# Build the block-diagonal key operand on GpSimd from a plain key tile and a block mask, and reorder the Vector and Scalar steps of each attention unit

A Trainium2 kernel in raw Bass, reviewed for correctness before it was run.

## The reference

~~~python
import numpy as np
import jax
import jax.numpy as jnp
def _softmax(x, axis=-1):
    return jax.nn.softmax(x, axis=axis)
def _gelu(x):
    return jax.nn.gelu(x, approximate=True)
def _silu(x):
    return jax.nn.silu(x)
def _sigmoid(x):
    return jax.nn.sigmoid(x)
def _layernorm(x, axis=-1, eps=1e-05):
    m = jnp.mean(x, axis=axis, keepdims=True)
    v = jnp.var(x, axis=axis, keepdims=True)
    return (x - m) / jnp.sqrt(v + eps)
def _scatter_add(tgt, idx, src, axis=0):
    return tgt.at[idx].add(src)
def _segment_sum(src, seg, n):
    return jax.ops.segment_sum(src, seg, n)
kernel_name = 'mk_seq_preln_d1_jaxref_r8_38cda3'
def setup_inputs(seed: int=0):
    np.random.seed(seed)
    _w = jnp.asarray
    def _L0_attn_setup():
        import jax, jax.numpy as jnp
        import numpy as np
        HEADS, D_MODEL, D_V = (16, 128, 64)
        D_K = D_MODEL // HEADS
        key = jax.random.key(seed)
        k1, k2, k3, k4, k5 = jax.random.split(key, 5)
        B, T = (2, 256)
        s = 1.0 / np.sqrt(D_MODEL)
        return {'x': jax.random.normal(k1, (B, T, D_MODEL), dtype=jnp.float32), 'Wq': jax.random.normal(k2, (D_MODEL, HEADS * D_K), dtype=jnp.float32) * s, 'Wk': jax.random.normal(k3, (D_MODEL, HEADS * D_K), dtype=jnp.float32) * s, 'Wv': jax.random.normal(k4, (D_MODEL, HEADS * D_V), dtype=jnp.float32) * s, 'Wo': jax.random.normal(k5, (HEADS * D_V, D_MODEL), dtype=jnp.float32) * (1.0 / np.sqrt(HEADS * D_V))}
    _L0_attn_in = _L0_attn_setup()
    def _L0_ffn_setup():
        import jax, jax.numpy as jnp
        import numpy as np
        NUM_EXPERTS = 8
        EXPERT_CAPACITY = 2.0
        key = jax.random.key(seed)
        k1, k2, k3, k4 = jax.random.split(key, 4)
        B, T, C, H, E = (4, 512, 128, 512, NUM_EXPERTS)
        x = jax.random.normal(k1, (B, T, C), jnp.float32)
        gate_w = jax.random.normal(k2, (C, E), jnp.float32) * 0.02
        w1 = jax.random.normal(k3, (E, C, H), jnp.float32) * 0.02
        w2 = jax.random.normal(k4, (E, H, C), jnp.float32) * 0.02
        return {'x': x, 'gate_w': gate_w, 'w1': w1, 'w2': w2}
    _L0_ffn_in = _L0_ffn_setup()
    _d = {'L0_attn_x': _L0_attn_in['x'], 'L0_attn_Wq': _L0_attn_in['Wq'], 'L0_attn_Wk': _L0_attn_in['Wk'], 'L0_attn_Wv': _L0_attn_in['Wv'], 'L0_attn_Wo': _L0_attn_in['Wo'], 'L0_ffn_gate_w': _L0_ffn_in['gate_w'], 'L0_ffn_w1': _L0_ffn_in['w1'], 'L0_ffn_w2': _L0_ffn_in['w2']}
    _x0 = _d['L0_attn_x']
    _d['L0_attn_x'] = jax.random.normal(jax.random.fold_in(jax.random.key(seed), 1), (16, 256, 128), dtype=_x0.dtype)
    del _x0
    return _d
def reference(L0_attn_x, L0_attn_Wq, L0_attn_Wk, L0_attn_Wv, L0_attn_Wo, L0_ffn_gate_w, L0_ffn_w1, L0_ffn_w2):
    def _L0_attn_ref(x, Wq, Wk, Wv, Wo):
        import jax, jax.numpy as jnp
        import numpy as np
        HEADS, D_MODEL, D_V = (16, 128, 64)
        D_K = D_MODEL // HEADS
        B, T, _ = x.shape
        scale = jnp.asarray(np.sqrt(D_K), x.dtype)
        q = (x @ Wq).reshape(B, T, HEADS, D_K).transpose(0, 2, 1, 3)
        k = (x @ Wk).reshape(B, T, HEADS, D_K).transpose(0, 2, 1, 3)
        v = (x @ Wv).reshape(B, T, HEADS, D_V).transpose(0, 2, 1, 3)
        scores = jnp.einsum('bhqd,bhkd->bhqk', q, k) / scale
        causal = jnp.triu(jnp.ones((T, T), dtype=bool), k=1)
        scores = jnp.where(causal, jnp.asarray(-jnp.inf, scores.dtype), scores)
        attn = jax.nn.softmax(scores, axis=-1)
        ctx = jnp.einsum('bhqk,bhkd->bhqd', attn, v)
        out = ctx.transpose(0, 2, 1, 3).reshape(B, T, HEADS * D_V)
        return out @ Wo
    def _L0_ffn_ref(x, gate_w, w1, w2):
        import jax, jax.numpy as jnp
        import numpy as np
        NUM_EXPERTS = 8
        EXPERT_CAPACITY = 2.0
        B, T, C = x.shape
        E = gate_w.shape[1]
        cap = int(EXPERT_CAPACITY * T / E)
        scores = jnp.einsum('BTC,CE->BTE', x, gate_w)
        probs = jax.nn.softmax(scores, axis=-1)
        probs_et = jnp.transpose(probs, (0, 2, 1))
        top_p, top_idx = jax.lax.top_k(probs_et, cap)
        xin = jnp.take_along_axis(x[:, None, :, :], top_idx[..., None], axis=2)
        h = jax.nn.gelu(jnp.einsum('BElC,ECH->BElH', xin, w1), approximate=False)
        y = jnp.einsum('BElH,EHC->BElC', h, w2)
        y = y * top_p[..., None]
        b_idx = jnp.arange(B)[:, None, None]
        out = jnp.zeros((B, T, C), x.dtype).at[b_idx, top_idx].add(y)
        return out
    x = L0_attn_x
    x = x + _L0_attn_ref(_layernorm(x, axis=-1), L0_attn_Wq, L0_attn_Wk, L0_attn_Wv, L0_attn_Wo)
    x = x + _L0_ffn_ref(_layernorm(x, axis=-1), L0_ffn_gate_w, L0_ffn_w1, L0_ffn_w2)
    return x
_drawn_inputs = setup_inputs
def setup_inputs(seed=0):
    import zlib
    import numpy as np
    out = dict(_drawn_inputs(seed))
    spreads = {}
    factors = {'L0_ffn_gate_w': 5.358, 'L0_ffn_w1': 4.79, 'L0_ffn_w2': 4.711}
    for name, (base, spread) in spreads.items():
        noise = np.random.default_rng([zlib.crc32(name.encode()), seed]).standard_normal(out[name].shape)
        drawn = base * np.exp(spread * noise) if base else spread * noise
        out[name] = jnp.asarray(drawn.astype(out[name].dtype))
    for name, factor in factors.items():
        out[name] = (out[name] * factor).astype(out[name].dtype)
    return out
~~~

## The kernel before

This version passed the check below.

Parts that the change does not touch are left out, as marked.

~~~python
import numpy as np
import concourse.bass as bass
from concourse import mybir
from contextlib import ExitStack
F32 = mybir.dt.float32
F32R = mybir.dt.float32r
BF16 = mybir.dt.bfloat16
ALU = mybir.AluOpType
ACT = mybir.ActivationFunctionType
AX = mybir.AxisListType
P = 128
B, T, D = 16, 256, 128
TB = T // P
H, DK, DV = 16, 8, 64
HG = 4
G = H // HG
ROWS = P // HG
UNITS = B * G
E, FF = 8, 512
CAP = 2 * T // E
HC = FF // P
EPS = 1e-5
MASKED = -1e30
RING = 2
def has(index, n):
    return not isinstance(index, int) or 0 <= index < n
def await_count(engine, sem, count):
    if not isinstance(count, int) or count > 0:
        engine.wait_ge(sem, count)
def bcast(ap, axis, n):
    ap = ap.unsqueeze(axis)
    shape = list(ap.shape)
    shape[axis] = n
    return ap.broadcast_to(shape)
def f32(ap):
    return ap.bitcast(F32)
def block_kernel(nc, x, w_q, w_k, w_v, w_o, gate_w, w1, w2, out):
    x_tiles = x.rearrange("b (t p) d -> p (b t) d", p=P)
    out_tiles = out.rearrange("b (t p) d -> p (b t) d", p=P)
    with ExitStack() as ctx:
        def sb(name, shape, dt=F32, scope=ctx):
            return scope.enter_context(nc.sbuf_tensor(name, shape, dt))
        def sem(name, scope=ctx):
            return scope.enter_context(nc.semaphore(name))
# ... lines 45 to 56 left out
def attention(nc, x_tiles, w_q, w_k, w_v, w_o, gate_w, w1, w2,
              x_all, xg_hi, xg_lo, gate_logit, ident, w1_raw, w2_sb, experts_loaded):
    with ExitStack() as ctx:
        def sb(name, shape, dt=F32):
            return ctx.enter_context(nc.sbuf_tensor(name, shape, dt))
        def ps(name, shape):
            return ctx.enter_context(nc.psum_tensor(name, shape, F32))
        def sem(name):
            return ctx.enter_context(nc.semaphore(name))
        wqk_raw = sb("wqk_raw", [P, 2, H * DK])
        wv_raw = sb("wv_raw", [P, H * DV])
        wqk_hi = sb("wqk_hi", [P, 2, H, 4, DK], F32R)
        wqk_lo = sb("wqk_lo", [P, 2, H, 4, DK], F32R)
        wv_hi = sb("wv_hi", [P, H * DV], F32R)
        wv_lo = sb("wv_lo", [P, H * DV], F32R)
        wo_sb = sb("wo_sb", [P, H * DV // P, D])
        gate_sb = sb("gate_sb", [P, E])
        ident_bf = sb("ident_bf", [P, P], BF16)
        causal = sb("causal", [P, P], BF16)
        neg_half = sb("neg_half", [P, TB])
        eps_sb = sb("eps_sb", [P, TB])
        low_row = sb("low_row", [P, 2, HG, 4, DK])
        low_diag = sb("low_diag", [P, 2, P])
        minus_low = sb("minus_low", [P, 2])
        holds_wait = sb("holds_wait", [P, 1])
        bn6 = sb("bn6", [P, TB, 6])
        mv1 = sb("mv1", [P, TB, 2])
        var1 = sb("var1", [P, TB])
        rstd1 = sb("rstd1", [P, TB])
        xn1 = sb("xn1", [P, TB, D])
        bn6b = sb("bn6b", [P, TB, 6])
        mv2 = sb("mv2", [P, TB, 2])
        var2 = sb("var2", [P, TB])
        rstd2 = sb("rstd2", [P, TB])
        xn2 = sb("xn2", [P, TB, D])
        xn2T = sb("xn2T", [P, T])
        xT_hi = [sb(f"xT_hi{r}", [P, T], F32R) for r in range(RING)]
        xT_lo = [sb(f"xT_lo{r}", [P, T], F32R) for r in range(RING)]
        v_sb = [sb(f"v_sb{r}", [P, TB, H * DV]) for r in range(RING)]
        ctxT = [sb(f"ctxT{r}", [P, H * DV // P, T]) for r in range(RING)]
        qk_hi = [sb(f"qk_hi{r}", [P, 2, T], F32R) for r in range(RING)]
        qT = [sb(f"qT{r}", [P, T], F32R) for r in range(RING)]
        k_diag = [sb(f"k_diag{r}", [P, HG, T], F32R) for r in range(RING)]
        neg_max = sb("neg_max", [P, RING, 2, HG])
        sums = sb("sums", [P, RING, 2, HG])
        inv = sb("inv", [P, RING, 2, HG])
        prob = [sb(f"prob{r}", [P, HG * 3 * P]) for r in range(RING)]
        probn = [sb(f"probn{r}", [P, HG * 3 * P]) for r in range(RING)]
        probT = [sb(f"probT{r}", [P, HG * 3 * P]) for r in range(RING)]
        s0_ps = ps("s0_ps", [P, HG, P])
        s1_ps = ps("s1_ps", [P, HG, T])
        t_ps = [ps(f"t_ps{r}", [P, 512]) for r in range(RING)]
        ctx_ps = ps("ctx_ps", [P, 2, T])
        misc_ps = [ps(f"misc_ps{r}", [P, 512]) for r in range(RING)]
        x_loaded = [sem(f"x_loaded{i}") for i in range(4)]
        wqk_loaded = sem("wqk_loaded")
        wv_loaded = sem("wv_loaded")
        wo_loaded = sem("wo_loaded")
        consts = sem("consts")
        consts2 = sem("consts2")
        low_rows = sem("low_rows")
        low_diags = sem("low_diags")
        lows_ready = sem("lows_ready")
        diag_zero = sem("diag_zero")
        w_hi = sem("w_hi")
        w_lo = sem("w_lo")
        bn1_done = sem("bn1_done")
        stats1 = sem("stats1")
        var1_done = sem("var1_done")
        rstd1_done = sem("rstd1_done")
        xn1_ready = sem("xn1_ready")
        xT_done = sem("xT_done")
        xT_hi_done = sem("xT_hi_done")
        xT_ready = sem("xT_ready")
        qk_done = sem("qk_done")
        qk_hi_done = sem("qk_hi_done")
        qk_ready = sem("qk_ready")
        v_done = sem("v_done")
        v_ready = sem("v_ready")
        s0_done = sem("s0_done")
        s1_done = sem("s1_done")
        max0 = sem("max0")
        max1 = sem("max1")
        exp0 = sem("exp0")
        exp1 = sem("exp1")
        inv0 = sem("inv0")
        inv1 = sem("inv1")
        normed = sem("normed")
        t_done = sem("t_done")
        t_act = sem("t_act")
# ... lines 147 to 162 left out
        XPART = B // 4
# ... lines 164 to 173 left out
        def _(sp):
# ... lines 175 to 179 left out
            sp.dma_start(gate_sb[:, :], gate_w).then_inc(wo_loaded, 16)
            for i in range(1, 4):
                part = slice(i * XPART * TB, (i + 1) * XPART * TB)
                sp.dma_start(x_all[:, part, :], x_tiles[:, part, :]).then_inc(x_loaded[i], 16)
            sp.dma_start(w1_raw[:, :, :], w1.rearrange("e c h -> c e h")).then_inc(experts_loaded, 16)
            sp.dma_start(w2_sb[:, :, :, :], w2.rearrange("e (k p) c -> p e k c", p=P)).then_inc(experts_loaded, 16)
        @block.gpsimd
        def _(pool):
            nc.gpsimd.memset(ident[:, :], 0.0).then_inc(consts, 1)
            nc.gpsimd.memset(ident_bf[:, :], 0.0).then_inc(consts, 1)
            nc.gpsimd.memset(causal[:, :], 0.0).then_inc(consts, 1)
            nc.gpsimd.memset(neg_half[:, :], -0.5)
            nc.gpsimd.memset(eps_sb[:, :], EPS).then_inc(consts, 1)
            pool.wait_ge(consts, 4)
            for m in (ident, ident_bf):
                nc.gpsimd.affine_select(out=m[:, :], in_=m[:, :], compare_op=ALU.not_equal, fill=1.0, base=0,
                                        pattern=[[-1, P]], channel_multiplier=1).then_inc(consts2, 1)
            nc.gpsimd.affine_select(out=causal[:, :], in_=causal[:, :], compare_op=ALU.is_ge, fill=MASKED,
                                    base=0, pattern=[[-1, P]], channel_multiplier=1).then_inc(consts2, 1)
            def batch(b, par):
                for j in range(G):
                    u, r = b * G + j, j % RING
                    if has(u, UNITS):
                        pool.wait_ge(inv0, u + 1)
                        await_count(pool, t_done, (u - 1) * 3)
                        nc.gpsimd.tensor_tensor(
                            probn[r][:, 0:HG * P].rearrange("p (i k) -> p i k", i=HG),
                            prob[r][:, 0:HG * P].rearrange("p (i k) -> p i k", i=HG),
                            bcast(inv[:, r, 0, :], 2, P), ALU.mult).then_inc(normed, 1)
                    if j == 3 and has(b + 2, B):
                        pool.wait_ge(stats1, b + 3)
                        nc.gpsimd.tensor_tensor(var1[:, :], mv1[:, :, 1], eps_sb[:, :], ALU.add).then_inc(var1_done, 1)
                        pool.wait_ge(var1_done, b + 3)
                        nc.gpsimd.tensor_tensor(rstd1[:, :], var1[:, :], neg_half[:, :], ALU.pow).then_inc(rstd1_done, 1)
                    if j == 0 and has(b - 2, B):
                        pool.wait_ge(stats2, b - 1)
                        nc.gpsimd.tensor_tensor(var2[:, :], mv2[:, :, 1], eps_sb[:, :], ALU.add).then_inc(var2_done, 1)
                        pool.wait_ge(var2_done, b - 1)
                        nc.gpsimd.tensor_tensor(rstd2[:, :], var2[:, :], neg_half[:, :], ALU.pow).then_inc(rstd2_done, 1)
                    if has(u, UNITS):
                        pool.wait_ge(inv1, u + 1)
                        nc.gpsimd.tensor_tensor(
                            probn[r][:, HG * P:].rearrange("p (i k) -> p i k", i=HG),
                            prob[r][:, HG * P:].rearrange("p (i k) -> p i k", i=HG),
                            bcast(inv[:, r, 1, :], 2, T), ALU.mult).then_inc(normed, 1)
            batches(pool, batch)
        @block.scalar
        def _(act):
            act.wait_ge(wqk_loaded, 32)
            for w in range(2):
                nc.scalar.activation(wqk_hi[:, w, :, :, :],
                                     bcast(wqk_raw[:, w, :].rearrange("p (h d) -> p h d", h=H), 2, 4),
                                     ACT.Copy, scale=(DK ** -0.5 if w == 0 else 1.0)).then_inc(w_hi, 1)
            act.wait_ge(wv_loaded, 16)
            nc.scalar.activation(wv_hi[:, :], wv_raw[:, :], ACT.Copy).then_inc(w_hi, 1)
            def exps(r, block_, scores, keys, first, done):
                for i in range(HG):
                    last = nc.scalar.activation(
                        prob[r][:, first + i * keys:first + (i + 1) * keys], scores[:, i, :], ACT.Exp,
                        bias=neg_max[:, r, block_, i:i + 1], accum_out=sums[:, r, block_, i:i + 1])
                last.then_inc(done, 1)
            def batch(b, par):
                for j in range(G):
                    u = b * G + j
                    r1, r2, rm = (j + 1) % RING, j % RING, (j + 1) % RING
                    if has(u + 2, UNITS):
                        act.wait_ge(qk_done, u + 3)
                        await_count(act, qk_ready, u + 1)
                        nc.scalar.activation(qk_hi[r2][:, :, :],
                                             misc_ps[(3 * j) % 2][:, :].rearrange("p (a t) -> p a t", a=2),
                                             ACT.Copy).then_inc(qk_hi_done, 1)
                    if has(u + 1, UNITS):
                        act.wait_ge(max0, u + 2)
                        await_count(act, normed, u * 2)
                        exps(r1, 0, s0_ps, P, 0, exp0)
                    if has(u - 1, UNITS):
                        act.wait_ge(t_done, (u - 1) * 3 + 1)
                        await_count(act, ctx_done, u - 2)
                        nc.scalar.activation(probT[rm][:, 0:512], t_ps[rm][:, :], ACT.Copy).then_inc(t_act, 1)
                    if j == 1 and has(b + 1, B):
                        act.wait_ge(xT_done, b + 2)
                        nc.scalar.activation(xT_hi[1 - par][:, :], misc_ps[(3 * j + 1) % 2][:, 0:T],
                                             ACT.Copy).then_inc(xT_hi_done, 1)
                    if has(u + 2, UNITS):
                        w, q = u + 2, (j + 2) % G
                        vb = par if j < 2 else 1 - par
                        act.wait_ge(v_done, w + 1)
                        await_count(act, ctx_done, w - q - G)
                        nc.scalar.activation(v_sb[vb][:, q % 2, (q // 2) * 512:(q // 2 + 1) * 512],
                                             misc_ps[(3 * j) % 2][:, :], ACT.Copy).then_inc(v_ready, 1)
                    if has(u + 1, UNITS):
                        act.wait_ge(max1, u + 2)
                        exps(r1, 1, s1_ps, T, HG * P, exp1)
                    if has(u - 1, UNITS):
                        act.wait_ge(t_done, (u - 1) * 3 + 2)
                        nc.scalar.activation(probT[rm][:, 512:1024], t_ps[1 - rm][:, :], ACT.Copy).then_inc(t_act, 1)
                    if j == 2 and has(b - 2, B):
                        act.wait_ge(xn2_ready, b - 1)
                        nc.scalar.activation(xg_hi[:, bass.ds((b - 2) * TB, TB), :], xn2[:, :, :],
                                             ACT.Copy).then_inc(xg_hi_done, 1)
            batches(act, batch)
        @block.vector
        def _(dve):
            nc.vector.memset(low_row[:, :, :, :, :], 0.0).then_inc(low_rows, 1)
            dve.wait_ge(low_rows, 1)
            nc.vector.memset(low_row[:, 0, :, 2:4, :], -1.0)
            nc.vector.memset(low_row[:, 1, :, 1, :], -1.0)
            nc.vector.memset(low_row[:, 1, :, 3, :], -1.0).then_inc(low_rows, 1)
            dve.wait_ge(low_rows, 2)
            dve.wait_ge(consts2, 3)
            nc.vector.tensor_tensor(low_diag[:, :, :], low_row[:, :, :, :, :].rearrange("p a i r d -> p a (i r d)"),
                                    bcast(ident[:, :], 1, 2), ALU.mult).then_inc(low_diags, 1)
            dve.wait_ge(low_diags, 1)
            nc.vector.tensor_reduce(out=minus_low[:, :], in_=low_diag[:, :, :], axis=AX.X,
                                    op=ALU.add).then_inc(lows_ready, 1)
            for r in range(RING):
                nc.vector.memset(f32(k_diag[r][:, :, :]), 0.0).then_inc(diag_zero, 1)
            dve.wait_ge(lows_ready, 1)
            dve.wait_ge(diag_zero, RING)
            dve.wait_ge(w_hi, 2)
            nc.vector.scalar_tensor_tensor(
                out=wqk_lo[:, 0, :, 0, :],
                in0=wqk_raw[:, 0, :].rearrange("p (h d) -> p h d", h=H), scalar=DK ** -0.5,
                in1=f32(wqk_hi[:, 0, :, 0, :]), op0=ALU.mult, op1=ALU.subtract).then_inc(w_lo, 1)
            nc.vector.tensor_tensor(wqk_lo[:, 1, :, 0, :], wqk_raw[:, 1, :].rearrange("p (h d) -> p h d", h=H),
                                    f32(wqk_hi[:, 1, :, 0, :]), ALU.subtract).then_inc(w_lo, 1)
            dve.wait_ge(w_lo, 2)
            for w in range(2):
                nc.vector.tensor_copy(wqk_lo[:, w, :, 1:4, :], bcast(f32(wqk_lo[:, w, :, 0, :]), 2, 3)).then_inc(w_lo, 1)
            dve.wait_ge(w_hi, 3)
            nc.vector.tensor_tensor(wv_lo[:, :], wv_raw[:, :], f32(wv_hi[:, :]), ALU.subtract).then_inc(w_lo, 1)
# ... lines 311 to 317 left out
                for tb in range(TB):
                    last = nc.vector.bn_aggr(mv[:, tb, :], bn[:, tb, :])
                last.then_inc(stats_done, 1)
            def norm(dst, src, mv, rstd, done):
                for tb in range(TB):
                    last = nc.vector.tensor_scalar(dst[:, tb, :], src(tb), mv[:, tb, 0:1], rstd[:, tb:tb + 1],
                                                   ALU.subtract, ALU.mult)
                last.then_inc(done, 1)
            def batch(b, par):
                for j in range(G):
                    u = b * G + j
                    r1, r2, rm = (j + 1) % RING, j % RING, (j + 1) % RING
                    if has(u + 1, UNITS):
                        dve.wait_ge(s1_done, u + 2)
                        nc.vector.tensor_reduce(out=neg_max[:, r1, 1, :], in_=s1_ps[:, :, :], axis=AX.X,
                                                op=ALU.max, negate=True).then_inc(max1, 1)
                    if has(u + 2, UNITS):
                        w = u + 2
                        qk_ps = misc_ps[(3 * j) % 2][:, :].rearrange("p (a t) -> p a t", a=2)
                        dve.wait_ge(qk_hi_done, w + 1)
                        await_count(dve, s1_done, w - 1)
                        nc.vector.scalar_tensor_tensor(out=qT[r2][:, :], in0=f32(qk_hi[r2][:, 0, :]),
                                                       scalar=minus_low[:, 0:1], in1=qk_ps[:, 0, :],
                                                       op0=ALU.mult, op1=ALU.add)
                        for i in range(HG):
                            rows = slice(i * ROWS, (i + 1) * ROWS)
                            last = nc.vector.scalar_tensor_tensor(
                                out=k_diag[r2][rows, i, :], in0=f32(qk_hi[r2][rows, 1, :]),
                                scalar=minus_low[rows, 1:2], in1=qk_ps[rows, 1, :], op0=ALU.mult, op1=ALU.add)
                        last.then_inc(qk_ready, 1)
                    extra = misc_ps[(3 * j + 1) % 2]
                    if j == 0 and has(b - 3, B):
                        dve.wait_ge(gate_done, b - 2)
                        nc.vector.tensor_copy(gate_logit[:, bass.ds((b - 3) * TB, TB), :],
                                              extra[:, 0:TB * E].rearrange("p (t e) -> p t e", t=TB)).then_inc(gate_ready, 1)
                    if j == 1 and has(b + 1, B):
                        dve.wait_ge(xT_hi_done, b + 2)
                        nc.vector.tensor_tensor(xT_lo[1 - par][:, :], extra[:, 0:T], f32(xT_hi[1 - par][:, :]),
                                                ALU.subtract).then_inc(xT_ready, 1)
                    if j == 2 and has(b - 2, B):
                        dve.wait_ge(x2T_done, b - 1)
                        await_count(dve, gate_done, b - 2)
                        nc.vector.tensor_copy(xn2T[:, :], extra[:, 0:T]).then_inc(x2T_ready, 1)
                    if j == 3 and has(b - 1, B):
                        tiles = bass.ds((b - 1) * TB, TB)
                        dve.wait_ge(wo_done, b)
                        nc.vector.tensor_tensor(x_all[:, tiles, :], extra[:, 0:T].rearrange("p (t d) -> p t d", t=TB),
                                                x_all[:, tiles, :], ALU.add).then_inc(x1_ready, 1)
                    if has(u + 1, UNITS):
                        dve.wait_ge(exp0, u + 2)
                        nc.vector.reciprocal(inv[:, r1, 0, :], sums[:, r1, 0, :]).then_inc(inv0, 1)
                    if has(u - 2, UNITS):
                        cb = par if j >= 2 else 1 - par
                        g = (j - 2) % G
# ... lines 372 to 378 left out
                    if j == 1 and has(b - 2, B):
# ... lines 380 to 382 left out
                        norm(xn2, lambda tb: x_all[:, (b - 2) * TB + tb, :], mv2, rstd2, xn2_ready)
                    if has(u + 2, UNITS):
                        dve.wait_ge(s0_done, u + 3)
                        nc.vector.tensor_reduce(out=neg_max[:, r2, 0, :], in_=s0_ps[:, :, :], axis=AX.X,
                                                op=ALU.max, negate=True).then_inc(max0, 1)
                    if j == 2 and has(b - 2, B):
                        dve.wait_ge(xg_hi_done, b - 1)
# ... lines 390 to 399 left out
                    if j == 3 and has(b - 1, B):
                        dve.wait_ge(x1_ready, b)
                        await_count(dve, rstd2_done, b - 1)
                        norm_stats(lambda tb: x_all[:, (b - 1) * TB + tb, :], bn6b, mv2, bn2_done, b, stats2)
                    if has(u - 1, UNITS):
                        dve.wait_ge(t_done, (u - 1) * 3 + 3)
                        await_count(dve, ctx_done, u - 2)
                        nc.vector.tensor_copy(probT[rm][:, 1024:1536], t_ps[rm][:, :]).then_inc(t_dve, 1)
                    if has(u + 1, UNITS):
                        dve.wait_ge(exp1, u + 2)
                        nc.vector.reciprocal(inv[:, r1, 1, :], sums[:, r1, 1, :]).then_inc(inv1, 1)
            batches(dve, batch)
        @block.tensor
        def _(pe):
# ... lines 414 to 417 left out
            def split_product(out_, w_h, w_l, x_h, x_l):
                nc.tensor.matmul(out_, w_h, x_h, start=True, stop=False)
                nc.tensor.matmul(out_, w_h, x_l, start=False, stop=False)
                return nc.tensor.matmul(out_, w_l, x_h, start=False, stop=True)
            def wo_product(to, context, tb):
                chunks = H * DV // P
                for c in range(chunks):
                    last = nc.tensor.matmul(to[:, tb * D:(tb + 1) * D], context[:, c, tb * P:(tb + 1) * P],
                                            wo_sb[:, c, :], start=(c == 0), stop=(c == chunks - 1))
                return last
            def batch(b, par):
                for j in range(G):
                    u = b * G + j
                    r1, r2, rm = (j + 1) % RING, j % RING, (j + 1) % RING
                    if has(u + 1, UNITS):
                        pe.wait_ge(qk_ready, u + 2)
                        await_count(pe, exp1, u + 1)
                        for i in (0, 2):
                            nc.tensor.matmul(s1_ps[:, i:i + 2, :], qT[r1][:, P:T], k_diag[r1][:, i:i + 2, :],
                                             start=True, stop=False)
                            last = nc.tensor.matmul(s1_ps[:, i:i + 2, P:T], ident_bf[:, :], bcast(causal[:, :], 1, 2),
                                                    start=False, stop=True)
                        last.then_inc(s1_done, 1)
                    if j == 3 and has(b - 1, B):
                        wo_product(misc_ps[(3 * j + 1) % 2], ctxT[1 - par], 1).then_inc(wo_done, 1)
                    if has(u - 1, UNITS):
                        w = u - 1
                        pe.wait_ge(normed, w * 2 + 2)
                        q0 = probn[rm][:, 0:HG * P].rearrange("p (i k) -> p i k", i=HG)
                        q1 = probn[rm][:, HG * P:].rearrange("p (i k) -> p i k", i=HG)
                        for f in range(2):
                            await_count(pe, *((t_act, w * 2) if f == 0 else (t_dve, w)))
# ... lines 450 to 453 left out
                            last.then_inc(t_done, 1)
                    if has(u - 2, UNITS):
                        w, g = u - 2, (j - 2) % G
                        vb = par if j >= 2 else 1 - par
# ... lines 458 to 460 left out
                        await_count(pe, ctx_ready, w)
                        pt = probT[r2]
                        for pair in range(2):
                            for kb in range(TB):
                                for half in range(2):
                                    i = 2 * pair + half
                                    h = g * HG + i
                                    rhs = (pt[:, i * T:(i + 1) * T] if kb == 0 else
                                           pt[:, HG * T + i * P:HG * T + (i + 1) * P])
                                    last = nc.tensor.matmul(ctx_ps[half * DV:(half + 1) * DV, pair, kb * P:T],
                                                            v_sb[vb][:, kb, h * DV:(h + 1) * DV], rhs,
                                                            start=(kb == 0), stop=(kb == 1))
                        last.then_inc(ctx_done, 1)
                    if has(u + 2, UNITS):
                        w, q = u + 2, (j + 2) % G
                        xb = par if j < 2 else 1 - par
                        pe.wait_ge(qk_ready, w + 1)
                        toks = slice((q % 2) * P, (q % 2 + 1) * P)
                        cols = slice((q // 2) * 512, (q // 2 + 1) * 512)
                        split_product(misc_ps[(3 * j) % 2][:, :], xT_hi[xb][:, toks], xT_lo[xb][:, toks],
                                      wv_hi[:, cols], wv_lo[:, cols]).then_inc(v_done, 1)
                    if has(u - 1, UNITS):
                        w = u - 1
                        pe.wait_ge(t_act, w * 2 + 1)
                        t = t_ps[rm][:, :].rearrange("p (i q) -> p i q", i=HG)
                        for i in range(HG):
                            last = nc.tensor.transpose(t[:, i, :], q1[:, i, P:T], ident[:, :])
                        last.then_inc(t_done, 1)
                    if has(u + 2, UNITS):
                        pe.wait_ge(qk_ready, u + 3)
                        await_count(pe, exp0, u + 2)
                        nc.tensor.matmul(s0_ps[:, :, :], qT[r2][:, 0:P], k_diag[r2][:, :, 0:P], start=True, stop=False)
                        nc.tensor.matmul(s0_ps[:, :, :], ident_bf[:, :], bcast(causal[:, :], 1, HG),
                                         start=False, stop=True).then_inc(s0_done, 1)
                    if has(u + 3, UNITS):
                        w, g = u + 3, (j + 3) % G
                        xb = par if j < 1 else 1 - par
                        heads = slice(g * HG, (g + 1) * HG)
                        qk_ps = misc_ps[(3 * j + 1) % 2]
                        pe.wait_ge(xT_ready, b + 1 if j < 1 else b + 2)
                        await_count(pe, *[(gate_ready, b - 2), (xT_ready, b + 2 if has(b + 1, B) else B), (x2T_ready, b - 1),
                                          (x1_ready, b)][j])
                        for a in range(2):
                            last = split_product(qk_ps[:, a * T:(a + 1) * T],
                                                 wqk_hi[:, a, heads, :, :].rearrange("p h r d -> p (h r d)"),
                                                 wqk_lo[:, a, heads, :, :].rearrange("p h r d -> p (h r d)"),
                                                 xT_hi[xb][:, :], xT_lo[xb][:, :])
                        last.then_inc(qk_done, 1)
                    extra = misc_ps[(3 * j + 2) % 2]
                    if has(u + 2, UNITS):
                        pe.wait_ge(v_ready, u + 3)
                    if j == 0 and has(b + 1, B):
# ... lines 513 to 526 left out
                    if j == 3 and has(b - 2, B):
                        pe.wait_ge(x2T_ready, b - 1)
                        for tb in range(TB):
                            last = nc.tensor.matmul(extra[:, tb * E:(tb + 1) * E], xn2T[:, tb * P:(tb + 1) * P],
                                                    gate_sb[:, :], start=True, stop=True)
                        last.then_inc(gate_done, 1)
            batches(pe, batch)
def experts(nc, out_tiles, x_all, xg_hi, xg_lo, gate_logit, ident, w1_raw, w2_sb, experts_loaded):
    with ExitStack() as ctx:
        def sb(name, shape, dt=F32):
            return ctx.enter_context(nc.sbuf_tensor(name, shape, dt))
        def ps(name, shape):
            return ctx.enter_context(nc.psum_tensor(name, shape, F32))
        def sem(name):
            return ctx.enter_context(nc.semaphore(name))
        TILES = B * TB
        EP = E // 2
        QB = 4
        STEPS = range(-4, B + 6)
# ... lines 546 to 600 left out
        def _(sp):
# ... lines 602 to 604 left out
            sp.wait_ge(stored, 16 * B)
        @block.gpsimd
        def _(pool):
            nc.gpsimd.iota(slot_no[:, :], pattern=[[1, CAP]], base=1, channel_multiplier=0,
                           allow_small_or_imprecise_dtypes=True).then_inc(numbered, 1)
            nc.gpsimd.memset(zeros[:, :], 0.0).then_inc(numbered, 1)
        @block.scalar
        def _(act):
            act.wait_ge(route, 2)
            nc.scalar.activation(weight[:, :, :], shifted[:, :, :], ACT.Exp).then_inc(weight_done, 1)
            act.wait_ge(experts_loaded, 32)
            nc.scalar.activation(w1_hi[:, :, :], w1_raw[:, :, :], ACT.Copy).then_inc(w1_hi_done, 1)
            for n in STEPS:
                b = n + 4
                if has(b, B):
                    act.wait_ge(pick_done, b + 1)
                    await_count(act, h_done, (b // QB - 1) * 16)
                    nc.scalar.activation(xin_hi[b // QB % RING][:, :, b % QB, :], pick_hi_ps[:, :, :],
                                         ACT.Copy).then_inc(xin_hi_ready, 1)
                if has(n, B):
                    await_count(act, y_done, n - 1)
                    for k in range(4):
                        act.wait_ge(h_done, 4 * n + k + 1)
                        nc.scalar.activation(hT[n % RING][:, k // 2, 2 * (k % 2):2 * (k % 2) + 2, :],
                                             h_ps[k % 2][:, :, :], ACT.Gelu).then_inc(h_ready, 1)
                b = n - 5
                if has(b, B):
                    act.wait_ge(putT_done, b + 1)
                    await_count(act, out_done, b - 1)
                    nc.scalar.activation(putT[b % RING][:, :, :], putT_ps[:, :, :], ACT.Copy).then_inc(putT_ready, 1)
        @block.vector
        def _(dve):
            nc.vector.tensor_reduce(out=neg_top[:, :], in_=gate_logit[:, :, :], axis=AX.X, op=ALU.max,
                                    negate=True).then_inc(route, 1)
            dve.wait_ge(route, 1)
            nc.vector.tensor_tensor(shifted[:, :, :], gate_logit[:, :, :], bcast(neg_top[:, :], 2, E),
                                    ALU.add).then_inc(route, 1)
            dve.wait_ge(weight_done, 1)
            nc.vector.tensor_reduce(out=total[:, :], in_=weight[:, :, :], axis=AX.X, op=ALU.add).then_inc(route, 1)
            dve.wait_ge(route, 3)
            nc.vector.reciprocal(inv_total[:, :], total[:, :]).then_inc(route, 1)
            dve.wait_ge(route, 4)
            for tb in range(TB):
                last = nc.vector.tensor_tensor(
                    probs[:, tb, :, :], weight[:, :, :].rearrange("p (b t) e -> p t b e", t=TB)[:, tb, :, :],
                    bcast(inv_total[:, :].rearrange("p (b t) -> p t b", t=TB)[:, tb, :], 2, E), ALU.mult)
            last.then_inc(route, 1)
            dve.wait_ge(probsT_done, 1)
            nc.vector.tensor_copy(left[:, :], h_ps[0][:, 0, :]).then_inc(rounds, 1)
            for k in range(CAP // 8):
                dve.wait_ge(rounds, 2 * k + 1)
                nc.vector.max(out=top8[:, k, :], in_=left[:, :]).then_inc(rounds, 1)
                dve.wait_ge(rounds, 2 * k + 2)
                nc.vector.match_replace(out=left[:, :], in_to_replace=top8[:, k, :], in_values=left[:, :],
# ... lines 659 to 662 left out
            dve.wait_ge(numbered, 2)
            nc.vector.tensor_tensor_scan(running[:, :], taken[:, :], zeros[:, :], 0.0, ALU.add, ALU.add).then_inc(slots_done, 1)
            dve.wait_ge(slots_done, 2)
            nc.vector.tensor_tensor(slot_of[:, :], running[:, :], taken[:, :], ALU.mult).then_inc(slots_done, 1)
            dve.wait_ge(slotT_done, 1)
            nc.vector.tensor_copy(slotT[:, :, :, :].rearrange("p t b e -> p t (b e)"),
                                  h_ps[1][:, 0, :].rearrange("p (t n) -> p t n", t=TB)).then_inc(slotT_ready, 1)
            dve.wait_ge(slotT_ready, 1)
            def picks(b):
                if has(b, B):
                    await_count(dve, pick_done, b - 1)
                    for tb in range(TB):
                        last = nc.vector.tensor_tensor(
                            pick[b % RING][:, tb, :].rearrange("p (e s) -> p e s", e=E),
                            bcast(slot_no[:, :], 1, E), bcast(slotT[:, tb, b, :], 2, CAP), ALU.is_equal)
                    last.then_inc(pick_ready, 1)
            picks(0)
            for n in STEPS:
# ... lines 681 to 695 left out
                if has(b, B):
# ... lines 697 to 699 left out
                    for tb in range(TB):
                        for e in range(E):
                            last = nc.vector.tensor_scalar(
                                put[b % RING][:, tb, e * CAP:(e + 1) * CAP], slot_no[:, :],
                                slotT[:, tb, b, e:e + 1], probs[:, tb, b, e:e + 1], ALU.is_equal, ALU.mult)
                    last.then_inc(put_ready, 1)
                b = n - 6
                if has(b, B):
                    dve.wait_ge(out_done, b + 1)
                    nc.vector.tensor_tensor(x_all[:, b * TB:(b + 1) * TB, :], out_ps[:, :, :],
                                            x_all[:, b * TB:(b + 1) * TB, :], ALU.add).then_inc(out_ready, 1)
        @block.tensor
        def _(pe):
# ... lines 713 to 782 left out
INPUTS = ["L0_attn_x", "L0_attn_Wq", "L0_attn_Wk", "L0_attn_Wv", "L0_attn_Wo",
          "L0_ffn_gate_w", "L0_ffn_w1", "L0_ffn_w2"]
def kernel(**inputs):
# ... lines 786 to 789 left out
    for name in INPUTS:
        a = np.ascontiguousarray(inputs[name])
        arrays[f"in_{name}"] = a
        aps.append(nc.dram_tensor(f"in_{name}", a.shape, mybir.dt.from_np(a.dtype), kind="ExternalInput").ap())
    result = nc.dram_tensor("out_0", [B, T, D], F32, kind="ExternalOutput").ap()
# ... lines 795 to 798 left out
~~~

## The change

The change takes the block-diagonal expansion of the keys off the Vector engine. Vector now produces one full-partition `kT` tile per unit, and GpSimd multiplies it by a constant 0/1 mask `own_block` to fill all of `k_diag`, so four partial-partition instructions and the initial zeroing disappear. A new semaphore `k_ready` tells TensorE when the scores may start. Vector now splits q and k before taking the second score maximum, and Scalar runs the second exponential before copying v, which shortens the path through each unit.

~~~diff
--- before.py
+++ after.py
@@ -72,8 +72,9 @@
         wo_sb = sb("wo_sb", [P, H * DV // P, D])
         gate_sb = sb("gate_sb", [P, E])
         ident_bf = sb("ident_bf", [P, P], BF16)
         causal = sb("causal", [P, P], BF16)
+        own_block = sb("own_block", [P, HG])
         neg_half = sb("neg_half", [P, TB])
         eps_sb = sb("eps_sb", [P, TB])
         low_row = sb("low_row", [P, 2, HG, 4, DK])
         low_diag = sb("low_diag", [P, 2, P])
@@ -95,8 +96,9 @@
         v_sb = [sb(f"v_sb{r}", [P, TB, H * DV]) for r in range(RING)]
         ctxT = [sb(f"ctxT{r}", [P, H * DV // P, T]) for r in range(RING)]
         qk_hi = [sb(f"qk_hi{r}", [P, 2, T], F32R) for r in range(RING)]
         qT = [sb(f"qT{r}", [P, T], F32R) for r in range(RING)]
+        kT = [sb(f"kT{r}", [P, T], F32R) for r in range(RING)]
         k_diag = [sb(f"k_diag{r}", [P, HG, T], F32R) for r in range(RING)]
         neg_max = sb("neg_max", [P, RING, 2, HG])
         sums = sb("sums", [P, RING, 2, HG])
         inv = sb("inv", [P, RING, 2, HG])
@@ -116,9 +118,8 @@
         consts2 = sem("consts2")
         low_rows = sem("low_rows")
         low_diags = sem("low_diags")
         lows_ready = sem("lows_ready")
-        diag_zero = sem("diag_zero")
         w_hi = sem("w_hi")
         w_lo = sem("w_lo")
         bn1_done = sem("bn1_done")
         stats1 = sem("stats1")
@@ -130,8 +131,9 @@
         xT_ready = sem("xT_ready")
         qk_done = sem("qk_done")
         qk_hi_done = sem("qk_hi_done")
         qk_ready = sem("qk_ready")
+        k_ready = sem("k_ready")
         v_done = sem("v_done")
         v_ready = sem("v_ready")
         s0_done = sem("s0_done")
         s1_done = sem("s1_done")
@@ -188,8 +190,11 @@
             nc.gpsimd.memset(ident[:, :], 0.0).then_inc(consts, 1)
             nc.gpsimd.memset(ident_bf[:, :], 0.0).then_inc(consts, 1)
             nc.gpsimd.memset(causal[:, :], 0.0).then_inc(consts, 1)
             nc.gpsimd.memset(neg_half[:, :], -0.5)
+            for i in range(HG):
+                nc.gpsimd.memset(own_block[i * ROWS:(i + 1) * ROWS, :], 0.0)
+                nc.gpsimd.memset(own_block[i * ROWS:(i + 1) * ROWS, i:i + 1], 1.0)
             nc.gpsimd.memset(eps_sb[:, :], EPS).then_inc(consts, 1)
             pool.wait_ge(consts, 4)
             for m in (ident, ident_bf):
                 nc.gpsimd.affine_select(out=m[:, :], in_=m[:, :], compare_op=ALU.not_equal, fill=1.0, base=0,
@@ -205,8 +210,13 @@
                         nc.gpsimd.tensor_tensor(
                             probn[r][:, 0:HG * P].rearrange("p (i k) -> p i k", i=HG),
                             prob[r][:, 0:HG * P].rearrange("p (i k) -> p i k", i=HG),
                             bcast(inv[:, r, 0, :], 2, P), ALU.mult).then_inc(normed, 1)
+                    if has(u + 2, UNITS):
+                        pool.wait_ge(qk_ready, u + 3)
+                        await_count(pool, s1_done, u + 1)
+                        nc.gpsimd.tensor_tensor(k_diag[r][:, :, :], bcast(f32(kT[r][:, :]), 1, HG),
+                                                bcast(own_block[:, :], 2, T), ALU.mult).then_inc(k_ready, 1)
                     if j == 3 and has(b + 2, B):
                         pool.wait_ge(stats1, b + 3)
                         nc.gpsimd.tensor_tensor(var1[:, :], mv1[:, :, 1], eps_sb[:, :], ALU.add).then_inc(var1_done, 1)
                         pool.wait_ge(var1_done, b + 3)
@@ -259,18 +269,18 @@
                     if j == 1 and has(b + 1, B):
                         act.wait_ge(xT_done, b + 2)
                         nc.scalar.activation(xT_hi[1 - par][:, :], misc_ps[(3 * j + 1) % 2][:, 0:T],
                                              ACT.Copy).then_inc(xT_hi_done, 1)
+                    if has(u + 1, UNITS):
+                        act.wait_ge(max1, u + 2)
+                        exps(r1, 1, s1_ps, T, HG * P, exp1)
                     if has(u + 2, UNITS):
                         w, q = u + 2, (j + 2) % G
                         vb = par if j < 2 else 1 - par
                         act.wait_ge(v_done, w + 1)
                         await_count(act, ctx_done, w - q - G)
                         nc.scalar.activation(v_sb[vb][:, q % 2, (q // 2) * 512:(q // 2 + 1) * 512],
                                              misc_ps[(3 * j) % 2][:, :], ACT.Copy).then_inc(v_ready, 1)
-                    if has(u + 1, UNITS):
-                        act.wait_ge(max1, u + 2)
-                        exps(r1, 1, s1_ps, T, HG * P, exp1)
                     if has(u - 1, UNITS):
                         act.wait_ge(t_done, (u - 1) * 3 + 2)
                         nc.scalar.activation(probT[rm][:, 512:1024], t_ps[1 - rm][:, :], ACT.Copy).then_inc(t_act, 1)
                     if j == 2 and has(b - 2, B):
@@ -291,12 +301,9 @@
                                     bcast(ident[:, :], 1, 2), ALU.mult).then_inc(low_diags, 1)
             dve.wait_ge(low_diags, 1)
             nc.vector.tensor_reduce(out=minus_low[:, :], in_=low_diag[:, :, :], axis=AX.X,
                                     op=ALU.add).then_inc(lows_ready, 1)
-            for r in range(RING):
-                nc.vector.memset(f32(k_diag[r][:, :, :]), 0.0).then_inc(diag_zero, 1)
             dve.wait_ge(lows_ready, 1)
-            dve.wait_ge(diag_zero, RING)
             dve.wait_ge(w_hi, 2)
             nc.vector.scalar_tensor_tensor(
                 out=wqk_lo[:, 0, :, 0, :],
                 in0=wqk_raw[:, 0, :].rearrange("p (h d) -> p h d", h=H), scalar=DK ** -0.5,
@@ -326,26 +333,24 @@
             def batch(b, par):
                 for j in range(G):
                     u = b * G + j
                     r1, r2, rm = (j + 1) % RING, j % RING, (j + 1) % RING
-                    if has(u + 1, UNITS):
-                        dve.wait_ge(s1_done, u + 2)
-                        nc.vector.tensor_reduce(out=neg_max[:, r1, 1, :], in_=s1_ps[:, :, :], axis=AX.X,
-                                                op=ALU.max, negate=True).then_inc(max1, 1)
                     if has(u + 2, UNITS):
                         w = u + 2
                         qk_ps = misc_ps[(3 * j) % 2][:, :].rearrange("p (a t) -> p a t", a=2)
                         dve.wait_ge(qk_hi_done, w + 1)
                         await_count(dve, s1_done, w - 1)
+                        await_count(dve, k_ready, w - 1)
                         nc.vector.scalar_tensor_tensor(out=qT[r2][:, :], in0=f32(qk_hi[r2][:, 0, :]),
                                                        scalar=minus_low[:, 0:1], in1=qk_ps[:, 0, :],
                                                        op0=ALU.mult, op1=ALU.add)
-                        for i in range(HG):
-                            rows = slice(i * ROWS, (i + 1) * ROWS)
-                            last = nc.vector.scalar_tensor_tensor(
-                                out=k_diag[r2][rows, i, :], in0=f32(qk_hi[r2][rows, 1, :]),
-                                scalar=minus_low[rows, 1:2], in1=qk_ps[rows, 1, :], op0=ALU.mult, op1=ALU.add)
-                        last.then_inc(qk_ready, 1)
+                        nc.vector.scalar_tensor_tensor(out=kT[r2][:, :], in0=f32(qk_hi[r2][:, 1, :]),
+                                                       scalar=minus_low[:, 1:2], in1=qk_ps[:, 1, :],
+                                                       op0=ALU.mult, op1=ALU.add).then_inc(qk_ready, 1)
+                    if has(u + 1, UNITS):
+                        dve.wait_ge(s1_done, u + 2)
+                        nc.vector.tensor_reduce(out=neg_max[:, r1, 1, :], in_=s1_ps[:, :, :], axis=AX.X,
+                                                op=ALU.max, negate=True).then_inc(max1, 1)
                     extra = misc_ps[(3 * j + 1) % 2]
                     if j == 0 and has(b - 3, B):
                         dve.wait_ge(gate_done, b - 2)
                         nc.vector.tensor_copy(gate_logit[:, bass.ds((b - 3) * TB, TB), :],
@@ -429,9 +434,9 @@
                 for j in range(G):
                     u = b * G + j
                     r1, r2, rm = (j + 1) % RING, j % RING, (j + 1) % RING
                     if has(u + 1, UNITS):
-                        pe.wait_ge(qk_ready, u + 2)
+                        pe.wait_ge(k_ready, u + 2)
                         await_count(pe, exp1, u + 1)
                         for i in (0, 2):
                             nc.tensor.matmul(s1_ps[:, i:i + 2, :], qT[r1][:, P:T], k_diag[r1][:, i:i + 2, :],
                                              start=True, stop=False)
@@ -486,9 +491,9 @@
                         for i in range(HG):
                             last = nc.tensor.transpose(t[:, i, :], q1[:, i, P:T], ident[:, :])
                         last.then_inc(t_done, 1)
                     if has(u + 2, UNITS):
-                        pe.wait_ge(qk_ready, u + 3)
+                        pe.wait_ge(k_ready, u + 3)
                         await_count(pe, exp0, u + 2)
                         nc.tensor.matmul(s0_ps[:, :, :], qT[r2][:, 0:P], k_diag[r2][:, :, 0:P], start=True, stop=False)
                         nc.tensor.matmul(s0_ps[:, :, :], ident_bf[:, :], bcast(causal[:, :], 1, HG),
                                          start=False, stop=True).then_inc(s0_done, 1)
~~~

## The check

The check is the build for the chip, then a run in the instruction-level simulator with its race detector on. The run must end, and the outputs must be finite and agree with the reference within bounds. The ways it can end:

A. it passes
B. a data race: two accesses to the same memory (SBUF, PSUM or DRAM) that nothing orders, a PSUM bank conflict among them
C. a semaphore race: a wait that different increments can meet, or an increment or clear that is not ordered with a wait and can change what the wait sees
D. deadlock or hang: instructions wait on each other for ever, whether the build finds the cycle, the simulator stops, or the run times out
E. NaN or inf turns up in an output or on the way
F. wrong values: finite, but they differ from the reference by more than the check allows
G. a read of memory that was never written or still holds another tile's data, or an access out of bounds
H. the build refuses the kernel: no space, an operand or instruction that the hardware rules do not allow, or a check of the builder such as low-precision accumulation
I. the chip stops the program with an error

## The review, before the run

The counts below use iteration `u` with `j = u mod 4`.

**kT.** Vector writes `kT[r2]` for unit u+2, and the instruction carries `.then_inc(qk_ready, 1)`. GpSimd reads it after `pool.wait_ge(qk_ready, u + 3)`. Reuse is guarded by `await_count(dve, k_ready, w - 1)`, that is k_ready ≥ u+1. GpSimd posts that count in iteration u-2 after reading unit u from the same slot. Safe.

**k_diag.** GpSimd writes unit u+2 after `await_count(pool, s1_done, u + 1)`. TensorE posts that in iteration u-1, after its last read of unit u; the s0 read came earlier on the same engine. The readers wait `k_ready` at u+2 for s1 and u+3 for s0, and both match the increments. The whole tile is written each time, so removing the `diag_zero` memsets leaves no unwritten bytes.

**qT.** TensorE now waits on `k_ready` instead of `qk_ready` before s1. GpSimd waited on `qk_ready` first, so the Vector write is ordered transitively. The guard `s1_done, w - 1` still covers reuse.

**misc_ps, qk_hi.** `qk_ready` is posted after the last read of `qk_ps`, so the v product and the next `qk_hi` copy stay ordered.

**Scalar reorder.** `exps(r1, 1, ...)` still follows the `normed` ≥ 2u wait in the same iteration, which protects `prob` and `sums`. `v_ready` comes later, but only the tail of the TensorE iteration needs it.

**Deadlock.**
- GpSimd's k_ready u+3 needs qk_ready u+3, then qk_hi_done u+3, then qk_done u+3, which TensorE posts in iteration u-1.
- Its preceding step needs inv0 u+1 and t_done 3(u-1), both from iteration u-1.
- s1 at iteration u needs k_ready u+2 and exp1 u+1, again from iteration u-1.
- In the prologue, u=-2 gives s1_done -1, which is skipped, and k_ready 1 feeds s1 at u=-1.
- No cycle appears.

**Space.** `kT` adds 2 KiB per partition. With the hidden globals estimated from their shapes, the total is near 200 KiB against roughly 208 KiB usable. The semaphore count is unchanged.

**Numerics.** `kT` times 1 or 0 reproduces the old blocks, and all values are finite. Shapes agree at [P, 4, 256] on all three operands. GpSimd writing a float32r output is new in the shown code and is a small build risk.

**own_block: the least trusted place.** For each i, GpSimd issues `memset(own_block[i * ROWS:(i + 1) * ROWS, :], 0.0)` and then `memset(own_block[i * ROWS:(i + 1) * ROWS, i:i + 1], 1.0)`. The second write overlaps column i of the first on the same 32 partitions. Neither carries an increment, and no wait stands between them. `pool.wait_ge(consts, 4)` comes only after all eight memsets. It orders the later reads, as it already did for `neg_half`, but it does not order the two writes against each other.

The Trainium skill's GPSIMD Engine Reference says a Pool instruction's completion does not hold back the next one. Each core works its own 16 partitions in sequence, so the bytes probably come out right on the chip. A detector that asks for a semaphore edge would still report the pair.

The existing code treats the same pattern as needing one. `low_row` is zeroed with an increment, followed by `dve.wait_ge(low_rows, 1)`, before its -1.0 memsets. The removed code did the same with `dve.wait_ge(diag_zero, RING)` before writing `k_diag`. Both were pure write-after-write on one engine. Only TensorE accumulation overlaps writes without a wait in the visible lines. A wait between the zero and one memsets, or writing disjoint columns, would remove the race between the two writes of a pair.

A 0.36, B 0.50, C 0.01, D 0.03, E 0.01, F 0.02, G 0.01, H 0.05, I 0.01

Forecast: B

## The result

The version failed with a data race.

~~~text
RaceCondition: Single-core race (core 0)
WRITE(own_block) without proper synchronization with prior op WRITE(own_block) which is Pool instruction #9, but this WRITE is only synchronized with Pool instructions through #4.
Prior Instruction I-69 :  PL Memset out=[dt.float32@own_block_set:[[4, 32], [1, 4]]] mode=Const constant=0 
Current Instruction I-70 :  PL Memset out=[dt.float32@own_block_set:[[4, 32], [1, 1]]] mode=Const constant=1065353216 
~~~

## The repair

A later version passed the same check. Against the failing version:

~~~diff
--- before.py
+++ after.py
@@ -185,28 +185,26 @@
                 sp.dma_start(x_all[:, part, :], x_tiles[:, part, :]).then_inc(x_loaded[i], 16)
             sp.dma_start(w1_raw[:, :, :], w1.rearrange("e c h -> c e h")).then_inc(experts_loaded, 16)
             sp.dma_start(w2_sb[:, :, :, :], w2.rearrange("e (k p) c -> p e k c", p=P)).then_inc(experts_loaded, 16)
         @block.gpsimd
         def _(pool):
             nc.gpsimd.memset(ident[:, :], 0.0).then_inc(consts, 1)
             nc.gpsimd.memset(ident_bf[:, :], 0.0).then_inc(consts, 1)
             nc.gpsimd.memset(causal[:, :], 0.0).then_inc(consts, 1)
             nc.gpsimd.memset(neg_half[:, :], -0.5)
-            for i in range(HG):
-                nc.gpsimd.memset(own_block[i * ROWS:(i + 1) * ROWS, :], 0.0)
-                nc.gpsimd.memset(own_block[i * ROWS:(i + 1) * ROWS, i:i + 1], 1.0)
             nc.gpsimd.memset(eps_sb[:, :], EPS).then_inc(consts, 1)
             pool.wait_ge(consts, 4)
             for m in (ident, ident_bf):
                 nc.gpsimd.affine_select(out=m[:, :], in_=m[:, :], compare_op=ALU.not_equal, fill=1.0, base=0,
                                         pattern=[[-1, P]], channel_multiplier=1).then_inc(consts2, 1)
             nc.gpsimd.affine_select(out=causal[:, :], in_=causal[:, :], compare_op=ALU.is_ge, fill=MASKED,
                                     base=0, pattern=[[-1, P]], channel_multiplier=1).then_inc(consts2, 1)
+            pool.wait_ge(lows_ready, 2)
             def batch(b, par):
                 for j in range(G):
                     u, r = b * G + j, j % RING
                     if has(u, UNITS):
                         pool.wait_ge(inv0, u + 1)
                         await_count(pool, t_done, (u - 1) * 3)
                         nc.gpsimd.tensor_tensor(
                             probn[r][:, 0:HG * P].rearrange("p (i k) -> p i k", i=HG),
                             prob[r][:, 0:HG * P].rearrange("p (i k) -> p i k", i=HG),
@@ -296,18 +294,20 @@
             nc.vector.memset(low_row[:, 1, :, 1, :], -1.0)
             nc.vector.memset(low_row[:, 1, :, 3, :], -1.0).then_inc(low_rows, 1)
             dve.wait_ge(low_rows, 2)
             dve.wait_ge(consts2, 3)
             nc.vector.tensor_tensor(low_diag[:, :, :], low_row[:, :, :, :, :].rearrange("p a i r d -> p a (i r d)"),
                                     bcast(ident[:, :], 1, 2), ALU.mult).then_inc(low_diags, 1)
             dve.wait_ge(low_diags, 1)
             nc.vector.tensor_reduce(out=minus_low[:, :], in_=low_diag[:, :, :], axis=AX.X,
                                     op=ALU.add).then_inc(lows_ready, 1)
+            nc.vector.tensor_reduce(out=own_block[:, :], in_=ident[:, :].rearrange("p (i r) -> p i r", i=HG),
+                                    axis=AX.X, op=ALU.add).then_inc(lows_ready, 1)
             dve.wait_ge(lows_ready, 1)
             dve.wait_ge(w_hi, 2)
             nc.vector.scalar_tensor_tensor(
                 out=wqk_lo[:, 0, :, 0, :],
                 in0=wqk_raw[:, 0, :].rearrange("p (h d) -> p h d", h=H), scalar=DK ** -0.5,
                 in1=f32(wqk_hi[:, 0, :, 0, :]), op0=ALU.mult, op1=ALU.subtract).then_inc(w_lo, 1)
             nc.vector.tensor_tensor(wqk_lo[:, 1, :, 0, :], wqk_raw[:, 1, :].rearrange("p (h d) -> p h d", h=H),
                                     f32(wqk_hi[:, 1, :, 0, :]), ALU.subtract).then_inc(w_lo, 1)
             dve.wait_ge(w_lo, 2)
~~~

## Which parts matter

Each of these was run through the same check:

- only the part of the repair at lines 194 to 196 (from `for i in range(HG):`) of the failing version: read memory that it had not written, or went out of bounds ("RuntimeError: Attempt to read data for sbuf tensor own_block (id: 23) accessed memory that's uninitialized")
- only the part of the repair at lines 204 to 204 (from `def batch(b, par):`) of the failing version: failed with a data race, as before
- only the part of the repair at lines 305 to 305 (from `dve.wait_ge(lows_ready, 1)`) of the failing version: failed with a data race, as before
- the repair without its part at lines 194 to 196 (from `for i in range(HG):`) of the failing version: failed with a data race, as before
- the repair without its part at lines 204 to 204 (from `def batch(b, par):`) of the failing version: passed the check
- the repair without its part at lines 305 to 305 (from `dve.wait_ge(lows_ready, 1)`) of the failing version: deadlocked ("DeadlockException: Deadlock detected! / simulate(): machine quiescent with 34 timeline(s) still parked — deadlock: /   core 0 I-1360: parked on SemWait { wait: SyncWait { sync_type: semaphore, id: 118, ant_name: Some("rstd1_done"), wait_mode: sem_ge_imm, wait_value: Some(1), wait_reg: None }, receive_overhead_ns: 7 }")

## Why

**The fault.** For each `i`, GpSimd issues two memsets into the same tile:

`nc.gpsimd.memset(own_block[i * ROWS:(i + 1) * ROWS, :], 0.0)`
`nc.gpsimd.memset(own_block[i * ROWS:(i + 1) * ROWS, i:i + 1], 1.0)`

The first covers 32 partitions by four columns. The second covers one of those columns on the same 32 partitions. The overlap is 32 elements, and the final mask depends on which write lands last.

Neither memset carries a `.then_inc`, and no wait stands between them. The next wait, `pool.wait_ge(consts, 4)`, comes after all eight, so it can order later work after the pairs but cannot order the two writes of a pair.

The report shows exactly this pair. The prior instruction writes `[[4, 32], [1, 4]]` with constant 0. The current one writes `[[4, 32], [1, 1]]` with constant 1065353216, which is the bit pattern of fp32 1.0. The detector had Pool ordered "through #4", while the zeroing memset was "#9". Program order on the Pool queue was therefore not accepted as ordering.

The printed patterns carry no start partition. They fit any of the four values of `i`.

**What the repair does.** It deletes the memset loop and builds the mask with one Vector instruction, a `tensor_reduce` with `op=ALU.add` over `ident` viewed as `"p (i r) -> p i r"`. Row p of the identity has its single 1 in column p, so summing each group of 32 columns gives 1 where p // 32 equals i and 0 elsewhere. That is the same mask, written once. Vector has already passed `dve.wait_ge(consts2, 3)`, so `ident` is complete by then.

**What the part runs show.**
- Deleting the loop alone ended in a read of uninitialised `own_block`, because nothing wrote it.
- Adding the Vector reduce alone, or the Pool wait alone, left the race. So did the whole repair without the deletion.
- The repair without the Vector reduce deadlocked. `lows_ready` then gets one increment, and `pool.wait_ge(lows_ready, 2)` stands before `batches(pool, batch)`. Pool is held there and never reaches the `rstd1_done` increment inside its batch. The printed parked wait, `rstd1_done` ≥ 1, depends on that increment; the engine that waits is not printed.
- The repair without `pool.wait_ge(lows_ready, 2)` passed.

The deletion and the Vector reduce together are therefore the cure, and a real one, since no overlapping pair of writes to `own_block` is left. The Pool wait is not needed for this check. The first read of `own_block` already follows `pool.wait_ge(qk_ready, u + 3)`, and `qk_ready` is posted by a Vector instruction later in the queue than the reduce.

**What has nothing to do with it.** `kT`, `k_ready`, the full-tile multiply into `k_diag` and the reordering of Scalar and Vector steps are untouched by the repair, and the repaired version passed with them.

A wait between the zero memsets and the one memsets on GpSimd, met by increments on the zero memsets, should order the two writes of each pair (not run).

## On a chip

Harm on a chip looks unlikely. The Trainium skill's GPSIMD Engine Reference says each Q7 core serves its own 16 partitions and starts the next instruction once its share of the last is finished, and both memsets of a pair cover the same 32 partitions. The page does not state that a core's two writes land in issue order, and nothing was run on a chip; if they landed reversed, a head's keys would be multiplied by 0.

## The review in hindsight

The review forecast B and named the exact pair of memsets that the tool reported. The deciding step was asking what separates two overlapping writes on one engine, and seeing that `pool.wait_ge(consts, 4)` "does not order the two writes against each other."

The comparison with `low_row`, where a zeroing memset is followed by `dve.wait_ge(low_rows, 1)`, supplied evidence from code that passed the check. It showed how such a pair was handled there.

The two other concerns it left open, SBUF space and a GpSimd write to a float32r tile, did not come about: the repaired version keeps both `kT` and that write, and it passed.

## What to carry to other kernels

When a change adds a constant built by fill-then-overwrite, look for a wait between the two writes even when both are on one engine: the race detector did not accept Pool program order for an overlapping pair. A semaphore wait after the group does not order its members against each other. Building the constant with one instruction from data already ordered leaves no such pair, though its readers must still be ordered after it. If a wait is added for it, count that the increments reach its value, since here the wait without its second increment deadlocked.
